# A change to a kernel

A Trainium2 kernel in raw Bass. Each change is traced through the code before it is run; then its result is given, and at the end why.

## The inputs

The reference program's inputs, by name, type and shape:

~~~text
x: float32 [4, 512, 256]
ctx_1024: float32 [4, 512, 256]
itok_BxS2_4_31999: int32 [4, 512]
ctxb_2048x64: float32 [4, 512, 64]
mask_1xS2_bf0: bool [1, 512]
L0_xattn_m_norm_w: float32 [256]
L0_xattn_in_proj_w: float32 [256, 1288]
L0_xattn_conv_w: float32 [768, 4]
L0_xattn_conv_b: float32 [768]
L0_xattn_dt_bias: float32 [8]
L0_xattn_A_log: float32 [8]
L0_xattn_D_skip: float32 [8]
L0_xattn_gnorm_w: float32 [512]
L0_xattn_out_proj_w: float32 [512, 256]
L0_xattn_ca_ln_w: float32 [256]
L0_xattn_ca_ln_b: float32 [256]
L0_xattn_Wq: float32 [256, 256]
L0_xattn_Wk: float32 [256, 256]
L0_xattn_Wv: float32 [256, 256]
L0_xattn_Wo: float32 [256, 256]
L1_xattn_W_q: float32 [256, 128]
L1_xattn_W_k: float32 [256, 128]
L1_xattn_W_v: float32 [256, 128]
L1_xattn_W_o: float32 [128, 256]
L1_xattn_w1: float32 [256, 256]
L1_xattn_b1: float32 [256]
L1_xattn_w2: float32 [256, 256]
L1_xattn_b2: float32 [256]
L2_xattn_q_norm_g: float32 [256]
L2_xattn_q_norm_b: float32 [256]
L2_xattn_kv_norm_g: float32 [256]
L2_xattn_kv_norm_b: float32 [256]
L2_xattn_Wq: float32 [256, 256]
L2_xattn_Wk: float32 [256, 256]
L2_xattn_Wv: float32 [256, 256]
L2_xattn_Wo: float32 [256, 256]
L2_xattn_bo: float32 [256]
L3_xattn_A: float32 [64, 64]
L3_xattn_Bmat: float32 [256, 64]
L3_xattn_Cmat: float32 [64, 256]
L3_xattn_W_in: float32 [256, 256]
L3_xattn_b_in: float32 [256]
L3_xattn_W_qkv: float32 [768, 256]
L3_xattn_b_qkv: float32 [768]
L3_xattn_W_o: float32 [256, 256]
L3_xattn_b_o: float32 [256]
L3_xattn_W_prog: float32 [256, 64]
L3_xattn_b_prog: float32 [256]
L3_xattn_g1: float32 [256]
L3_xattn_beta1: float32 [256]
L3_xattn_g2: float32 [256]
L3_xattn_beta2: float32 [256]
~~~

## The kernel

This version passes the check below. Parts that the changes do not touch are left out, as marked.

~~~python
from contextlib import ExitStack
import numpy as np
import concourse.bass as bass
from concourse import mybir
F32 = mybir.dt.float32
BF16 = mybir.dt.bfloat16
I32 = mybir.dt.int32
ALU = mybir.AluOpType
ACT = mybir.ActivationFunctionType
AX = mybir.AxisListType.X
P = 128
NB = 4
T = 512
D = 256
KD = D // P
# ... lines 16 to 21 stand in the diff
NST = 128
HM = 8
HP = DI // HM
XBC = DI + 2 * NST
XG = XBC // P
# ... lines 27 to 49 left out
QUADS = [(G, q) for G, (c, li, b) in enumerate(STAGES) for q in range(LAYERS[li].quads)]
NQ = len(QUADS)
TURN = NQ // NCH
FIRST_QUAD = [min(i for i, (g, _) in enumerate(QUADS) if g == G) for G in range(NS)]
OCTETS = [(G, w) for G, (c, li, b) in enumerate(STAGES) for w in range(LAYERS[li].quads // 2)]
OCTET_AT = {gw: o for o, gw in enumerate(OCTETS)}
# ... lines 56 to 66 left out
def pack_plan():
    sizes = [
        ("ident", P), ("neghalf", 1), ("inv512", 1),
        ("kvg2", KD), ("kvb2", KD), ("g31", KD), ("b31", KD), ("bk3", KD),
        ("mnorm", KD), ("gnorm", 4), ("convw", XG * CONV), ("convb", XG), ("dtb", HM), ("alog", HM), ("dskip", HM),
# ... lines 72 to 88 left out
PLAN, NPACK = pack_plan()
CUTS = [0] + [PLAN[name][0] for name in ("wk0", "wv0", "inw", "wq0")] + [NPACK]
def after_steps(li):
    step = dict(rd=0, rdT=1, on=2, wo=2, add=3)
# ... lines 93 to 95 left out
    step.update(xT=tp + 1, q=tp + 1, qT=tp + 2, u_hT=tp + 2, u_u=tp + 2, u_out=tp + 3)
# ... lines 97 to 101 left out
for _o, (_G, _w) in enumerate(OCTETS):
# ... lines 103 to 114 left out
def build(nc, x, ctx_in, probs, maskf, pack, kd, vd, out):
    with ExitStack() as stack:
# ... lines 117 to 119 left out
        def sem(name):
            if name not in sems:
                sems[name] = stack.enter_context(nc.semaphore(name))
            return sems[name]
        W = sb("W", [P, NPACK])
        def w(name, parts=None):
            a, n = PLAN[name]
            v = W[:, a:a + n]
            return v if parts is None else v.rearrange("p (k n) -> p k n", k=parts)
# ... lines 129 to 131 left out
        def wide(ap, n):
            return ap.unsqueeze(2).to_broadcast([P, ap.shape[1], n])
# ... lines 134 to 147 left out
        negA = sb("negA", [P, HM])
# ... lines 149 to 167 left out
        keep = UTraw[:, 12 * NT * HM:12 * NT * HM + T]
# ... lines 169 to 172 left out
        xc = [a1.take(XG * T).rearrange("p (g t) -> p g t", g=XG) for _ in range(NB)]
# ... lines 174 to 184 left out
        dts = UTraw[:, 0:12 * NT * HM].rearrange("p (i a h) -> p i a h", i=12, a=NT)
        Hst = SSraw[:, :].rearrange("p (b n) -> p b n", b=NB)
        a2 = Carve(arena[:, rest:17920])
        class Room:
            def __init__(self, at, seg, i):
                self.y, self.y2, self.xdt, self.zt, self.xr, self.xw, uT = (at.take(DI) for _ in range(7))
                self.uT = uT.rearrange("p (k n) -> p k n", k=4)
                self.seg = seg.rearrange("p (h n) -> p h n", h=HM)
                self.BG = sb(f"BG{i}", [P, 2, P])
                self.st = sb(f"stm{i}", [P, 4])
        seg0 = a2.take(HM * P)
        seg1 = a2.take(HM * P)
        rooms = [Room(Carve(W[:, PLAN["wk0"][0]:PLAN["wprog3"][0]]), seg0, 0), Room(a2, seg1, 1)]
        dAm = sb("dAm", [P, HM, P])
        dec = sb("dec", [P, 3, NT, HM])
# ... lines 200 to 216 left out
        ps = stack.enter_context(nc.psum_tensor("ps", [P, 8, 512], F32))
        bank = [[ps[:, 4 * s + i, :] for i in range(4)] for s in range(2)]
# ... lines 219 to 223 left out
        item = [ps[:, 6, :], ps[:, 7, :]]
        def item_of(k, j):
            b, at = divmod(k, NCH)
            return None if at == 0 else (b, 2 * (at - 1) + j)
        def number(bg):
            return bg[0] * XG + bg[1]
# ... lines 230 to 233 left out
        def first_bank(b):
            return bank[0][(b + 1) % NB]
# ... lines 236 to 248 left out
        def _(sp):
# ... lines 250 to 268 left out
            for k in range(NT):
                b, kt = divmod(k, NCH)
# ... lines 271 to 282 left out
            for G, (c, li, b) in enumerate(STAGES):
# ... lines 284 to 290 left out
            for i in range((NCH - 1) * NB):
                sp.wait_ge(sem("o_row"), i + 1)
                c, b = divmod(i, NB)
# ... lines 294 to 299 left out
        def _(pool):
# ... lines 301 to 304 left out
            pool.memset(ones_b[:, :], 1.0).then_inc(sem("zeroed"), 1)
            for i in range(NF):
                ins = pool.memset(xpad[i][:, 0:CONV - 1], 0.0)
            ins.then_inc(sem("zeroed"), 1)
# ... lines 309 to 316 left out
            def sum_probs():
                pool.wait_ge(sem("pb_in"), 16)
                nc.gpsimd.tensor_tensor(pbs, pb[:, :, 0, :], pb[:, :, 1, :], ALU.add).then_inc(sem("mod_pb"), 1)
                for i in range(2, NCH):
                    pool.wait_ge(sem("mod_pb"), i - 1)
                    nc.gpsimd.tensor_tensor(pbs, pbs, pb[:, :, i, :], ALU.add).then_inc(sem("mod_pb"), 1)
            def gate_root(k):
                t = rooms[k % 2].st
# ... lines 325 to 327 left out
                nc.gpsimd.tensor_scalar(t[:, 1:2], t[:, 0:1], 1.0 / DI, 4.0 * EPS, ALU.mult, ALU.add).then_inc(sem("m2_ve"), 1)
# ... lines 329 to 336 left out
            for k in range(NT):
                if k + 2 < NT:
                    c_root(k + 2)
                if k % NCH == NCH - 1 and k + 1 < NT:
# ... lines 341 to 349 stand in the diff
            pool.wait_ge(sem("m_soft"), 19)
            pool.wait_ge(sem("par1"), 16)
            masked_dA(0)
# ... lines 353 to 366 left out
            pool.memset(UT[:, 0, :], 0.0).then_inc(sem("zeroed"), 1)
# ... lines 368 to 383 left out
        def _(act):
# ... lines 385 to 397 left out
            def ctx_keys(k):
                X, s = side[k % 2], k % 2
                act.wait_ge(sem("c_proj"), 4 * k + 2)
                if k >= 2:
                    act.wait_ge(sem(f"c_st{s}"), 32 * (k // 2))
                nc.scalar.copy(KS[s][:, 3:5, :], X[2][:, 0:D].rearrange("p (g n) -> p g n", g=2))
                for g in range(2):
                    nc.scalar.activation(KS[s][:, 5 + g, :], X[2][:, D + g * P:D + (g + 1) * P],
                                         ACT.Identity, bias=col("bk3", g))
            def ctx_values(k):
                act.wait_ge(sem("c_proj"), 4 * k + 3)
                nc.scalar.copy(VS[k % 2][:, 0:384], side[k % 2][0][:, 0:384]).then_inc(sem("c_act"), 1)
            def keep_xT(b):
                act.wait_ge(sem("xt_tp"), 2 * b + 1)
                if b == 0:
                    act.wait_ge(sem("zeroed"), 2)
                nc.scalar.activation(XT[b][:, 0, :], item[0], ACT.Identity, scale=col("mnorm", 0)).then_inc(sem("xt_act"), 1)
            def keep_item(k, j):
                if item_of(k, j) is None:
                    return
                f = number(item_of(k, j))
                act.wait_ge(sem("m_in"), f + 1)
                if f >= NF:
                    act.wait_ge(sem("m_silu"), f - NF + 1)
                g = f % XG
                nc.scalar.copy(xpad[f % NF][:, CONV - 1:], item[j])
                nc.scalar.activation(acc[f % NF], item[j], ACT.Identity, bias=col("convb", g),
                                     scale=col("convw", g * CONV + CONV - 1)).then_inc(sem("m_fa"), 1)
            def silu(k, j):
                if item_of(k, j) is None:
                    return
                f = number(item_of(k, j))
                b, g = divmod(f, XG)
                act.wait_ge(sem("m_fc"), (f + 1) * (CONV - 1))
                if f == (NB - 1) * XG:
                    act.wait_ge(sem("mask_rows"), 16 * 12)
                nc.scalar.activation(xc[b][:, g, :], acc[f % NF], ACT.Silu).then_inc(sem("m_silu"), 1)
            ctx_ev(0)
            for k in range(NT):
                if k:
                    keep_item(k - 1, 1)
                if k + 1 < NT:
                    ctx_ev(k + 1)
# ... lines 441 to 460 stand in the diff
                act.wait_ge(sem("L0_xtp"), b + 1)
                for kk in range(KD):
                    ins = nc.scalar.activation(first_xT_of[b][:, kk, :], first_bank(b)[:, kk * P:(kk + 1) * P], ACT.Identity,
                                               bias=col("lnb0", kk), scale=col("lng0", kk))
                ins.then_inc(sem("L0_xT"), 1)
            def first_qT(b):
# ... lines 467 to 484 stand in the diff
                    elif k >= 2:
# ... lines 486 to 491 stand in the diff
                        act.wait_ge(sem("m_out"), k - 2)
                    nc.scalar.copy(rooms[(k - 1) % 2].uT.rearrange("p k n -> p (k n)"), bank[(k - 1) % 2][1]).then_inc(sem("m_uT"), 1)
                if k < NT:
                    act.wait_ge(sem("m_xr"), k + 1)
                    for h in range(HM):
# ... lines 497 to 503 stand in the diff
                        for b in FIRST_AT[NT - 2]:
                            first_xT(b)
# ... lines 506 to 511 stand in the diff
                                                   scale=dec[:, 1, k, h:h + 1])
                    if k < FT:
                        ins.then_inc(sem("m_xw"), 1)
# ... lines 515 to 521 stand in the diff
                act.wait_ge(sem("m_utp"), NT)
                act.wait_ge(sem("m_out"), NT - 2)
                nc.scalar.copy(rooms[(NT - 1) % 2].uT.rearrange("p k n -> p (k n)"), bank[(NT - 1) % 2][1]).then_inc(sem("m_uT"), 1)
            def picks():
# ... lines 526 to 605 left out
            def weights_of(Q, a):
# ... lines 607 to 610 left out
                nc.scalar.activation(Pr[:, a, :], ps[:, a, :], ACT.Exp, bias=nmax[:, u % 32:u % 32 + 1],
# ... lines 612 to 667 left out
        def _(dve):
            def mask_parts():
                nc.vector.tensor_scalar(m_tmp[:, 0, :], m_row[:, :].bitcast(I32), -1e9, None, ALU.mult).then_inc(sem("mod_dve"), 1)
# ... lines 671 to 680 left out
            def mod_rows():
                dve.wait_ge(sem("mod_mm"), 2)
                nc.vector.tensor_tensor(cm[S3:, :], item[0][S3:S3 + NB, 0:D], w("bprog3")[S3:S3 + NB, :],
                                        ALU.add).then_inc(sem("mod_dve"), 1)
            own = dict(stats=0, sums=0)
            def norm_stats(kind, n, i, src):
# ... lines 687 to 691 left out
                nc.vector.tensor_scalar(st[i][:, 8:9], st[i][:, 7:8], EPS, None, ALU.add).then_inc(sem(f"{kind}_ve"), 1)
            def norm_rows(kind, n, i, src, dst):
                dve.wait_ge(sem(f"{kind}_rs"), n)
                nc.vector.tensor_scalar(dst, src, st[i][:, 6:7], st[i][:, 9:10], ALU.subtract,
                                        ALU.mult).then_inc(sem(f"{kind}_nrm"), 1)
# ... lines 697 to 703 left out
            def ctx_keys(k):
                X, s, kt = side[k % 2], k % 2, k % NCH
                dve.wait_ge(sem("c_proj"), 4 * k + 1)
                if k >= 2:
                    dve.wait_ge(sem(f"c_st{s}"), 32 * (k // 2))
                nc.vector.tensor_tensor(KS[s][:, 0:2, :], X[1][:, 0:256].rearrange("p (g n) -> p g n", g=2),
                                        keep[:, kt * P:(kt + 1) * P].unsqueeze(1).to_broadcast([P, 2, P]), ALU.mult)
                nc.vector.tensor_copy(KS[s][:, 2, :], X[1][:, 256:384]).then_inc(sem("c_keys"), 1)
            def ctx_values(k):
                X, s = side[k % 2], k % 2
                dve.wait_ge(sem("c_proj"), 4 * k + 4)
                nc.vector.tensor_copy(VS[s][:, 384:640], X[1][:, 0:256])
                dve.wait_ge(sem("c_act"), k + 1)
                if k == 0:
                    dve.wait_ge(sem("par_v"), 16)
                nc.vector.tensor_tensor(VS[s][:, 640:896], X[1][:, 256:512], w("bv3"), ALU.add).then_inc(sem("c_dve"), 1)
            def x_square(k):
                b, c = divmod(k, NCH)
# ... lines 722 to 725 left out
                nc.vector.tensor_tensor_reduce(out=NX[:, c, :], in0=RES[:, c * NB + b, :], in1=RES[:, c * NB + b, :],
                                               scale=1.0, scalar=0.0, op0=ALU.mult, op1=ALU.add,
                                               accum_out=stx[:, 0, b, c:c + 1]).then_inc(sem("x_ss"), 1)
                if c == NCH - 1:
                    dve.wait_ge(sem("x_ss"), k + 1)
                    nc.vector.tensor_scalar(stx[:, 1, b, :], stx[:, 0, b, :], 1.0 / D, EPS, ALU.mult,
                                            ALU.add).then_inc(sem("x_ve"), 1)
            def x_rows(b):
                dve.wait_ge(sem("x_rs"), b + 1)
                for c in range(NCH):
                    ins = nc.vector.tensor_scalar(NX[:, c, :], RES[:, c * NB + b, :], stx[:, 2, b, c:c + 1], None, ALU.mult)
                ins.then_inc(sem("x_nrm"), 1)
            def keep_xT(b):
                dve.wait_ge(sem("xt_tp"), 2 * b + 2)
                nc.vector.tensor_scalar(XT[b][:, 1, :], item[1], col("mnorm", 1), None, ALU.mult).then_inc(sem("xt_dve"), 1)
            def conv(k, j):
                if item_of(k, j) is None:
                    return
                f = number(item_of(k, j))
                g = f % XG
                dve.wait_ge(sem("m_fa"), f + 1)
                for i in range(CONV - 1):
                    if i:
                        dve.wait_ge(sem("m_fc"), f * (CONV - 1) + i)
                    nc.vector.scalar_tensor_tensor(acc[f % NF], xpad[f % NF][:, i:i + T], col("convw", g * CONV + i),
                                                   acc[f % NF], ALU.mult, ALU.add).then_inc(sem("m_fc"), 1)
            def out_weights():
                dve.wait_ge(sem("par1"), 16)
                for k in range(4):
                    ins = nc.vector.tensor_scalar(w("outw", 4)[:, k, :], w("outw", 4)[:, k, :], col("gnorm", k), None, ALU.mult)
                ins.then_inc(sem("weights"), 1)
            def late_weights():
                dve.wait_ge(sem("par_late"), 16)
                nc.vector.tensor_scalar(at2[0:S3, 0:S3], W[0:S3, PLAN["at3"][0]:PLAN["at3"][0] + S3], 0.5, None, ALU.mult)
                nc.vector.tensor_scalar(bq3[:, :], w("bq3"), L3.scale, None, ALU.mult)
                nc.vector.tensor_scalar(half16q[:, :], w("half16"), L1.scale, None, ALU.mult)
                nc.vector.tensor_copy(cm[0:S3, :], W[0:S3, PLAN["cmat3"][0]:PLAN["cmat3"][0] + D]).then_inc(sem("weights"), 1)
            d = lambda k: dts[:, k, :, :]
            def time_steps(b):
                dve.wait_ge(sem("m_dt0"), b + 1)
                ins = nc.vector.tensor_tensor(dts[:, 0, b::NB, :], item[0][:, 0:NCH * HM].rearrange("p (c h) -> p c h", c=NCH),
                                              w("dtb").unsqueeze(1).to_broadcast([P, NCH, HM]), ALU.add)
                ins.then_inc(sem("m_dt"), 1)
            def softplus_front():
                dve.wait_ge(sem("m_dt"), NB)
# ... lines 771 to 777 stand in the diff
                nc.vector.reciprocal(d(9), d(4)).then_inc(sem("m_soft"), 1)
                dve.wait_ge(sem("m_soft"), 5)
                nc.vector.tensor_tensor(d(5), d(3), d(9), ALU.mult).then_inc(sem("m_soft"), 1)
                dve.wait_ge(sem("m_soft"), 6)
# ... lines 782 to 790 stand in the diff
                nc.vector.scalar_tensor_tensor(d(10), d(8), 2.0, d(1), ALU.mult, ALU.add).then_inc(sem("m_soft"), 1)
                dve.wait_ge(sem("m_exp"), 2)
                nc.vector.tensor_scalar(negA[:, :], negA[:, :], -1.0, None, ALU.mult).then_inc(sem("m_exp"), 1)
                dve.wait_ge(sem("m_exp"), 3)
                dve.wait_ge(sem("m_soft"), 18)
                nc.vector.tensor_tensor(d(11), d(10), negA[:, :].unsqueeze(1).to_broadcast([P, NT, HM]),
                                        ALU.mult).then_inc(sem("m_soft"), 1)
# ... lines 798 to 802 left out
            nc.vector.tensor_scalar(keep, keep.bitcast(I32), -1.0, 1.0, ALU.mult, ALU.add)
# ... lines 804 to 806 left out
            dve.wait_ge(sem("zeroed"), 2)
            for k in range(NT):
                b, at = divmod(k, NCH)
                if k == NCH:
                    mod_rows()
                if at == 1:
# ... lines 813 to 819 stand in the diff
                    conv(k - 1, 1)
# ... lines 821 to 830 stand in the diff
                    x_rows(b + 1)
                else:
                    ctx_values(k)
                    if b + 1 < NB:
# ... lines 835 to 850 stand in the diff
                    late_weights()
                if k == NT - 1:
                    first_rows(0)
                    first_rows(1)
                if k < NT:
# ... lines 856 to 861 stand in the diff
                        dve.wait_ge(sem("m_H"), k - 1)
# ... lines 863 to 877 stand in the diff
                    nc.vector.scalar_tensor_tensor(RES[:, k - 1, :], bank[(k - 1) % 2][0][:, 0:D],
                                                   rooms[(k - 1) % 2].st[:, 2:3], RES[:, k - 1, :],
                                                   ALU.mult, ALU.add).then_inc(sem("m_x1"), 1)
                if k == NT - 1:
                    first_stats(2)
                    first_stats(3)
# ... lines 884 to 904 stand in the diff
            def last_sum():
                dve.wait_ge(sem("m2_rs"), NT)
                dve.wait_ge(sem("m_out"), NT)
                nc.vector.scalar_tensor_tensor(RES[:, NT - 1, :], X[0][:, 0:D], q.st[:, 2:3], RES[:, NT - 1, :],
                                               ALU.mult, ALU.add).then_inc(sem("m_x1"), 1)
# ... lines 910 to 917 left out
            def add(dst, src, other, name, n):
                nc.vector.tensor_tensor(dst, src, other, ALU.add).then_inc(sem(name), 1)
                dve.wait_ge(sem(name), n)
            def add_more(dst, src, other):
                own["sums"] += 1
                add(dst, src, other, "row_sum", own["sums"])
            def chain_of(o, b):
# ... lines 925 to 939 left out
                else:
                    nc.vector.tensor_copy(rdw.rearrange("p (h n) -> p h n", h=8), wide(rden[:, :], 32)).then_inc(sem("rdw"), 1)
# ... lines 942 to 944 left out
                if l.dh == 16:
                    nc.vector.tensor_tensor(oT[i][:, wq, :], ov[o % 2][:, 0:P], X[:, D:D + P], ALU.mult).then_inc(sem("on"), 1)
                else:
                    nc.vector.tensor_tensor(oT[i][:, 0:2, :].rearrange("p a n -> p (a n)"), ov[o % 2], X[:, D:],
                                            ALU.mult).then_inc(sem("on"), 1)
# ... lines 950 to 953 left out
                yield step["add"]
                dve.wait_ge(sem(f"{l.name}_op"), n)
                if li == 0:
                    add(row, res, X[:, D:2 * D], "x2", n)
                if li == 1:
                    add(row, row, X[:, D:2 * D], "x3", n)
# ... lines 960 to 966 left out
                if li == 2:
                    nc.vector.tensor_tensor(orows[i], X[:, D:2 * D], w("bo2"), ALU.add).then_inc(sem("L2_pre"), 1)
# ... lines 969 to 977 left out
            def silu_step(c, j):
                n = c * P + j
                dve.wait_ge(sem("r_th"), n + 1)
                nc.vector.scalar_tensor_tensor(R2[0:S3, j + 1, :], th3[:, :], 1.0, psR[0:S3, NB * j:NB * (j + 1)],
                                               ALU.add, ALU.mult).then_inc(sem("r_r"), 1)
                if j == P - 1:
# ... lines 984 to 986 left out
                    nc.vector.scalar_tensor_tensor(SS[0:S3, c * P:(c + 1) * P, :], R2[0:S3, 1:, :], 0.5,
                                                   UT[:, c * P + 1:(c + 1) * P + 1, :], ALU.mult, ALU.add
# ... lines 989 to 1001 left out
            def keep_odd_values(Q):
# ... lines 1003 to 1008 left out
                nc.vector.scalar_tensor_tensor(ov[o % 2][:, 0:P], psT[:, 0:P], col("half16", 1), ov[o % 2][:, 0:P], ALU.mult,
                                               ALU.add).then_inc(sem("u_cv"), 1)
# ... lines 1011 to 1043 left out
            nc.vector.tensor_scalar(R2[0:S3, 0, :], R2[0:S3, 0, :], 0.5, None, ALU.mult).then_inc(sem("e_half"), 1)
            for i in range((NCH - 1) * NB):
                dve.wait_ge(sem("o_mm"), (i | 1) + 1)
                nc.vector.tensor_tensor(RES[:, i, :], RES[:, i, :], early_out(i), ALU.add).then_inc(sem("o_row"), 1)
            dve.wait_ge(sem("e_r"), P)
            nc.vector.tensor_tensor(SS[0:S3, T - P:, :], R2[0:S3, 1:, :], UT[:, T - P + 1:, :], ALU.add).then_inc(sem("e_half"), 1)
            for b in range(NB):
                dve.wait_ge(sem("o_mm"), (NCH - 1) * NB + b + 1)
                row = RES[:, (NCH - 1) * NB + b, :]
                nc.vector.tensor_tensor(row, row, ps[:, b, 0:D], ALU.add).then_inc(sem("o_row"), 1)
        @block.tensor
        def _(pe):
            mm = nc.tensor.matmul
# ... lines 1057 to 1061 left out
            def proj_T(dst, wname, src, n):
                for g in range(n):
                    for kk in range(KD):
                        ins = mm(dst[:, g * P:(g + 1) * P], w(wname, KD)[:, kk, g * P:(g + 1) * P], src[:, kk, :],
                                 start=kk == 0, stop=kk == KD - 1)
                return ins
            def proj(dst, wname, src, n, parts=KD, at_col=0):
                for kk in range(parts):
                    ins = mm(dst, src[:, kk, :], w(wname, parts)[:, kk, at_col:at_col + n], start=kk == 0, stop=kk == parts - 1)
# ... lines 1071 to 1081 left out
            def ctx_keys(k):
                X, s = side[k % 2], k % 2
                pe.wait_ge(sem("c_ev"), k + 1)
                if k >= 2:
                    pe.wait_ge(sem("c_dve"), k - 1)
                if k == 0:
                    pe.wait_ge(sem("par_k"), 16)
                proj_T(X[1][:, 0:256], "wk0", cT[s][0], 2)
                proj_T(X[1][:, 256:384], "wk1", cT[s][0], 1).then_inc(sem("c_proj"), 1)
                proj_T(X[2][:, 0:256], "wk2", cT[s][1], 2)
                proj_T(X[2][:, 256:512], "wk3", cT[s][2], 2).then_inc(sem("c_proj"), 1)
            def ctx_values(k):
                X, s = side[k % 2], k % 2
                if k == 0:
                    pe.wait_ge(sem("par_v"), 16)
                proj(X[0][:, 0:256], "wv0", cT[s][0], 256)
                proj(X[0][:, 256:384], "wv1", cT[s][0], 128).then_inc(sem("c_proj"), 1)
                pe.wait_ge(sem("c_keys"), k + 1)
                proj(X[1][:, 0:256], "wv2", cT[s][1], 256)
                proj(X[1][:, 256:512], "wv3", cT[s][2], 256).then_inc(sem("c_proj"), 1)
            def items(k, j):
                b, at = divmod(k, NCH)
                if at == 0:
                    if k:
                        pe.wait_ge(sem("m_fa"), b * XG + j - 1)
                    if k == NCH and j == 0:
                        pe.wait_ge(sem("mod_dve"), 7)
                    pe.wait_ge(sem("x_nrm"), b + 1)
                    for c in range(NCH):
                        ins = nc.tensor.transpose(item[j][:, c * P:(c + 1) * P], NX[:, c, j * P:(j + 1) * P], ident)
                    ins.then_inc(sem("xt_tp"), 1)
                    return
                f = number(item_of(k, j))
                if at == 1:
                    pe.wait_ge(sem("xt_act"), b + 1)
                    if j or b == 0:
                        pe.wait_ge(sem("par1"), 16)
                    pe.wait_ge(sem("xt_dve"), b + 1)
                else:
                    pe.wait_ge(sem("m_fa"), f - 1)
                    if at == 2 and j == 0:
                        pe.wait_ge(sem("m_dt"), b + 1)
                    if k == 3 and j == 0:
                        pe.wait_ge(sem("mod_pmT"), 1)
                g = f % XG
                for kk in range(KD):
                    ins = mm(item[j], inw[:, kk, DI + g * P:DI + (g + 1) * P], XT[b][:, kk, :], start=kk == 0, stop=kk == KD - 1)
                ins.then_inc(sem("m_in"), 1)
            def time_steps(b):
                pe.wait_ge(sem("m_fa"), b * XG + 1)
                for c in range(NCH):
                    for kk in range(KD):
                        ins = mm(item[0][:, c * HM:(c + 1) * HM], XT[b][:, kk, c * P:(c + 1) * P], inw[:, kk, DI + XBC:],
                                 start=kk == 0, stop=kk == KD - 1)
                ins.then_inc(sem("m_dt0"), 1)
            ctx_turn(0)
# ... lines 1138 to 1147 stand in the diff
                    pe.wait_ge(sem("m_fa"), 3)
                    pe.wait_ge(sem("mod_pb"), NCH - 1)
                    for b in range(NB):
                        ins = mm(item[0][0:S3, b:b + 1], pbs[:, b, :], w("inv512"), start=True, stop=True)
                    ins.then_inc(sem("mod_mm"), 1)
                if k == 3:
                    pe.wait_ge(sem("m_fa"), 5)
                    a = PLAN["wprog3"][0]
# ... lines 1156 to 1166 stand in the diff
                pe.wait_ge(sem("pre_nrm"), b + 1)
                turn(first_bank(b)[:, 0:D], first_nrm[b], KD).then_inc(sem("L0_xtp"), 1)
            def first_q(b):
                pe.wait_ge(sem("L0_xT"), b + 1)
                proj_T(first_bank(b)[:, D:], "wq0", first_xT_of[b], L0.groups).then_inc(sem("L0_q"), 1)
# ... lines 1172 to 1177 stand in the diff
                part = slice(c * P, (c + 1) * P)
                xs = xc[b]
                if k < NT:
                    pe.wait_ge(sem("m_dAm"), k + 1)
                    if k >= 2:
                        pe.wait_ge(sem("m_uT"), k - 1)
                        pe.wait_ge(sem("m_x1"), k - 1)
                        pe.wait_ge(sem("m_H" if k < FT + 2 else "m_zs"), k - 1)
                    for i in range(2):
                        ins = mm(X[1 + i], w("tri_gt"), dAm[:, 4 * i:4 * i + 4, :].rearrange("p h n -> p (h n)"),
                                 start=True, stop=True)
                    ins.then_inc(sem("m_rows"), 1)
                    if k < NB:
# ... lines 1191 to 1202 stand in the diff
                if k < NT:
# ... lines 1204 to 1210 stand in the diff
                    pe.wait_ge(sem("m_xr"), k + 1)
                    for kk in range(KD):
                        ins = mm(X[3], XT[b][:, kk, part], inw[:, kk, 0:DI], start=kk == 0, stop=kk == KD - 1)
                    ins.then_inc(sem("m_z"), 1)
                if k:
                    pe.wait_ge(sem("m_uT"), k)
# ... lines 1217 to 1223 stand in the diff
                        first_q(b)
                    pe.wait_ge(sem("m_zs"), NT - 1)
                if k < NT:
                    pe.wait_ge(sem("m_M"), 2 * k + 2)
                    pe.wait_ge(sem("m_xdt"), k + 1)
                    for h in range(HM):
                        ins = mm(X[2][:, h * HP:(h + 1) * HP], r.seg[:, h, :], r.xdt[:, h * HP:(h + 1) * HP], start=True,
                                 stop=True)
                    ins.then_inc(sem("m_intra"), 1)
                    if k < FT:
                        pe.wait_ge(sem("m_xw"), k + 1)
                        pe.wait_ge(sem("m_zs"), k + 1)
                        mm(X[3], r.BG[:, 0, :], r.xw, start=True, stop=True).then_inc(sem("m_state"), 1)
            pe.wait_ge(sem("m_x1"), NT - 1)
            pe.wait_ge(sem("mask_rows"), 16 * 12)
            for b in FIRST_AT[NT - 1]:
                first_turn(b)
# ... lines 1241 to 1247 stand in the diff
                proj(bank[(NT - 1) % 2][0][:, 0:D], "outw", rooms[(NT - 1) % 2].uT, D, 4).then_inc(sem("m_out"), 1)
            def queries(kind, l, n, b, step, freed=None):
                i = b % 2
                yield step["tp"]
# ... lines 1252 to 1262 left out
            def chain_of(o, b):
# ... lines 1264 to 1271 left out
                elif G < 2:
                    pe.wait_ge(sem("L0_qT"), NB)
                else:
# ... lines 1275 to 1277 left out
                    elif p + 1 < NCH:
# ... lines 1279 to 1308 left out
                for kk in range(KD):
                    ins = mm(X[0:S3, 0:P], w("bmat3", KD)[:, kk, :], hT[i][:, kk, :], start=kk == 0, stop=kk == KD - 1)
                ins.then_inc(sem("u_u"), 1)
                if c + 1 < NCH:
# ... lines 1313 to 1319 stand in the diff
            def last_preload(part):
                a3 = PLAN["at3"][0]
                weight = W[0:S3, a3:a3 + S3]
                at = (NCH - 1) * P
                if part == 0:
                    pe.wait_ge(sem("r_last"), NCH - 1)
                    pe.wait_ge(sem("u_out"), NB * NCH - 1)
                    mm(psR[0:S3, :], weight, UT[:, at:at + P, :].rearrange("p t b -> p (t b)"),
                       start=True, stop=True, skip_group_check=True).then_inc(sem("e_pre"), 1)
                else:
                    pe.wait_ge(sem("u_out"), NB * NCH)
                    mm(psR[0:S3, NB:].rearrange("p (t b) -> p t b", b=NB)[:, :, NB - 1], weight, UT[:, at + 1:at + P, NB - 1],
                       start=False, stop=True, skip_group_check=True)
            def early_outs(h):
                for i in EARLY_OUT.get(h, ()):
                    c, b = divmod(i, NB)
# ... lines 1336 to 1340 left out
                    mm(early_out(i), SS[:, c * P:(c + 1) * P, b], cm[:, :], start=True, stop=True).then_inc(sem("o_mm"), 1)
            def state_step(c, j, by_32=False):
# ... lines 1343 to 1349 left out
                if by_32:
                    for r in range(0, S3, 32):
                        ins = mm(psR[r:r + 32, NB * j:NB * (j + 1)], at2[:, r:r + 32], R2[:, j, :], start=False, stop=True,
                                 skip_group_check=True)
                    ins.then_inc(sem("r_z"), 1)
                else:
                    mm(psR[:, NB * j:NB * (j + 1)], at2[:, :], R2[:, j, :], start=False, stop=True,
                       skip_group_check=True).then_inc(sem("r_z"), 1)
            def scores(Q):
# ... lines 1359 to 1369 left out
                for g in range(4):
                    rows = slice(32 * g, 32 * g + 32)
                    ins = mm(ps[:, g, :], qT[b][rows, q, :], Ks[G % 4][rows, l.key_group(q), :], start=True, stop=l is not L0)
                if l is L0:
                    for g in range(4):
                        rows = slice(32 * g, 32 * g + 3)
                        ins = mm(ps[:, g, :], ones_b[rows, :], m_rows[rows, :], start=False, stop=True)
# ... lines 1377 to 1387 left out
            def values(Q):
# ... lines 1389 to 1395 left out
                for kt in range(NCH):
                    for g in range(4):
                        first = l.key_group(q) * P + 32 * g
                        ins = mm(psT[32 * g:32 * g + 32, 0:P], Vs[G % 4][:, kt, first:first + 32],
# ... lines 1400 to 1437 left out
            for j in range(P):
                if j:
                    pe.wait_ge(sem("e_r"), j)
                mm(psR[0:S3, NB * j:NB * (j + 1)], W[0:S3, a3:a3 + S3], R2[0:S3, j, :], start=False, stop=True,
# ... lines 1442 to 1444 left out
            for b in range(NB):
                mm(ps[:, b, 0:D], SS[:, T - P:, b], cm[:, :], start=True, stop=True).then_inc(sem("o_mm"), 1)
def kernel(**inputs):
# ... lines 1448 to 1500 left out
    for name, (first, n) in PLAN.items():
# ... lines 1502 to 1517 left out
~~~

## The check

Each version is built for the chip and then run in the instruction-level simulator with its race detector on. The run must end, and the outputs must be finite and agree with the reference within bounds. A version can fail by a data race, a semaphore race, a deadlock, NaN or inf, wrong values, a read of memory that it has not written, or a refusal by the build. The simulator fills memory that was never written with NaN and refuses most reads of bytes that still belong to an earlier tile.

## Change 1, to the kernel above

~~~diff
--- before.py
+++ after.py
@@ -16,6 +16,8 @@
 NCH = T // P
 NT = NB * NCH
 FT = (NCH - 1) * NB
+Z_AT = [2 * k - min(k, NB) for k in range(NT + 1)]
+Y_AT = [4 * k - 2 * min(k, NB) for k in range(NT + 1)]
 FIRST_AT = {NT - 2: (0, 1), NT - 1: (2, 3)}
 EPS = 1e-5
 DI = 512
@@ -341,9 +343,6 @@
                     x_root(k // NCH + 1)
                 if k == 0:
                     sum_probs()
-                if k == 4:
-                    pool.wait_ge(sem("mod_mm"), 1)
-                    pool.memset(Hst[:, :, :], 0.0).then_inc(sem("zeroed"), 1)
             def masked_dA(k):
                 nc.gpsimd.tensor_tensor(dAm[:, :, :], w("tri_le").unsqueeze(1).to_broadcast([P, HM, P]),
                                         wide(dts[:, 11, k, :], P), ALU.mult).then_inc(sem("m_dAm"), 1)
@@ -441,20 +440,23 @@
                 if k == 3:
                     act.wait_ge(sem("mod_mm"), 1)
                     nc.scalar.copy(pmT[:, :], item[0][0:S3, 0:NB]).then_inc(sem("mod_pmT"), 1)
-                if k:
-                    silu(k - 1, 0)
-                ctx_keys(k)
-                if k % NCH == 0:
-                    keep_xT(k // NCH)
-                keep_item(k, 0)
-                if k:
-                    silu(k - 1, 1)
-                ctx_values(k)
                 if k == NT - 2:
                     act.wait_ge(sem("m_soft"), 3)
                     nc.scalar.activation(dts[:, 3, :, :], dts[:, 2, :, :], ACT.Exp).then_inc(sem("m_exp"), 1)
                     nc.scalar.activation(negA[:, :], w("alog"), ACT.Exp).then_inc(sem("m_exp"), 1)
-            keep_item(NT - 1, 1)
+                if k:
+                    silu(k - 1, 0)
+                if k == NT - 1:
+                    keep_item(k, 0)
+                    keep_item(k, 1)
+                ctx_keys(k)
+                if k % NCH == 0:
+                    keep_xT(k // NCH)
+                if k < NT - 1:
+                    keep_item(k, 0)
+                if k:
+                    silu(k - 1, 1)
+                ctx_values(k)
             silu(NT - 1, 0)
             silu(NT - 1, 1)
             def first_xT(b):
@@ -467,18 +469,22 @@
                 act.wait_ge(sem("L0_q"), b + 1)
                 nc.scalar.activation(qT[b][:, 0:L0.quads, :].rearrange("p q n -> p (q n)"), first_bank(b)[:, D:2 * D], ACT.Copy,
                                      scale=L0.scale).then_inc(sem("L0_qT"), 1)
-            act.wait_ge(sem("m_decs"), 1)
-            nc.scalar.activation(dec[:, :, :, :].rearrange("p g k n -> p (g k n)"), bank[0][0][:, 0:3 * NT * HM],
-                                 ACT.Exp).then_inc(sem("m_dec"), 1)
+            def decays():
+                act.wait_ge(sem("m_decs"), 1)
+                nc.scalar.activation(dec[:, :, :, :].rearrange("p g k n -> p (g k n)"), item[0][:, 0:3 * NT * HM],
+                                     ACT.Exp).then_inc(sem("m_dec"), 1)
             for k in range(NT):
                 r, X = rooms[k % 2], bank[k % 2]
-                if k < NT:
+                def intra_weights():
                     act.wait_ge(sem("m_rows"), 2 * k + 1)
                     if k >= 2:
                         act.wait_ge(sem("m_intra"), k - 1)
                     for i in range(2):
                         ins = nc.scalar.activation(r.seg[:, 4 * i:4 * i + 4, :].rearrange("p g n -> p (g n)"), X[1 + i], ACT.Exp)
                     ins.then_inc(sem("m_E"), 1)
+                if k < NT:
+                    if k:
+                        intra_weights()
                     act.wait_ge(sem("m_rows"), 2 * k + 2)
                     if 2 <= k < FT + 2:
                         act.wait_ge(sem("m_state"), k - 1)
@@ -486,6 +492,9 @@
                         act.wait_ge(sem("m_intra"), k - 1)
                     nc.scalar.copy(r.BG[:, 0, :], X[0][:, 0:NST])
                     nc.scalar.copy(r.xr, X[3]).then_inc(sem("m_xr"), 1)
+                    if k == 0:
+                        intra_weights()
+                        decays()
                 if k:
                     act.wait_ge(sem("m_utp"), k)
                     if k >= 3:
@@ -497,7 +506,7 @@
                         ins = nc.scalar.activation(r.y2[:, h * HP:(h + 1) * HP], r.xr[:, h * HP:(h + 1) * HP], ACT.Identity,
                                                    scale=col("dskip", h))
                     ins.then_inc(sem("m_xD"), 1)
-                    act.wait_ge(sem("m_z"), 2 * k + 2)
+                    act.wait_ge(sem("m_z"), Z_AT[k + 1])
                     nc.scalar.activation(r.zt, X[3], ACT.Tanh, scale=0.5).then_inc(sem("m_zt"), 1)
                     if k == NT - 1:
                         act.wait_ge(sem("par_late"), 16)
@@ -506,6 +515,8 @@
                         for b in FIRST_AT[NT - 2]:
                             first_qT(b)
                     if k < FT:
+                        if k == 0:
+                            act.wait_ge(sem("m_dec"), 1)
                         act.wait_ge(sem("m_xdt"), k + 1)
                     for h in range(HM if k < FT else 0):
                         ins = nc.scalar.activation(r.xw[:, h * HP:(h + 1) * HP], r.xdt[:, h * HP:(h + 1) * HP], ACT.Identity,
@@ -515,7 +526,7 @@
                     if k == NT - 1:
                         for b in FIRST_AT[k]:
                             first_xT(b)
-                    act.wait_ge(sem("m_y"), 4 * k + 4)
+                    act.wait_ge(sem("m_y"), Y_AT[k + 1])
                     nc.scalar.activation(r.y2, r.y, ACT.Square, accum_out=r.st[:, 0:1]).then_inc(sem("m2_ss"), 1)
             act.wait_ge(sem("weights"), 2)
             def keep_last_uT():
@@ -771,7 +782,7 @@
                 nc.vector.tensor_scalar(d(1), d(0), 0.0, None, ALU.max).then_inc(sem("m_soft"), 2)
                 dve.wait_ge(sem("m_soft"), 2)
                 nc.vector.scalar_tensor_tensor(d(2), d(1), -2.0, d(0), ALU.mult, ALU.add).then_inc(sem("m_soft"), 1)
-            def softplus():
+            def softplus_series():
                 dve.wait_ge(sem("m_exp"), 1)
                 nc.vector.tensor_scalar(d(4), d(3), 2.0, None, ALU.add).then_inc(sem("m_soft"), 1)
                 dve.wait_ge(sem("m_soft"), 4)
@@ -782,9 +793,13 @@
                 nc.vector.tensor_tensor(d(6), d(5), d(5), ALU.mult).then_inc(sem("m_soft"), 1)
                 dve.wait_ge(sem("m_soft"), 7)
                 nc.vector.tensor_scalar(d(7), d(6), 1.0 / 19, None, ALU.mult).then_inc(sem("m_soft"), 1)
-                for n, q in enumerate((17, 15, 13, 11, 9, 7, 5, 3)):
+                series(0, 4)
+            def series(a, b):
+                for n, q in tuple(enumerate((17, 15, 13, 11, 9, 7, 5, 3)))[a:b]:
                     dve.wait_ge(sem("m_soft"), n + 8)
                     nc.vector.scalar_tensor_tensor(d(7), d(7), 1.0 / q, d(6), ALU.add, ALU.mult).then_inc(sem("m_soft"), 1)
+            def softplus():
+                series(4, 8)
                 dve.wait_ge(sem("m_soft"), 16)
                 nc.vector.scalar_tensor_tensor(d(8), d(7), 1.0, d(5), ALU.add, ALU.mult).then_inc(sem("m_soft"), 1)
                 dve.wait_ge(sem("m_soft"), 17)
@@ -813,7 +828,10 @@
                     keep_xT(b)
                 if at == 2:
                     time_steps(b)
-                ctx_keys(k)
+                if k == NT - 2:
+                    softplus_front()
+                if k < NT - 1:
+                    ctx_keys(k)
                 if k + 2 < NT:
                     ctx_norm(k + 2)
                 if k:
@@ -821,10 +839,13 @@
                 if k == 3:
                     mask_parts()
                 if k == NT - 2:
-                    softplus_front()
+                    softplus_series()
                 if k == NT - 1:
                     softplus()
+                    ctx_keys(k)
                 conv(k, 0)
+                if k == NT - 1:
+                    conv(k, 1)
                 if at == NCH - 1 and b + 1 < NB:
                     x_square(NCH * (b + 1) + at)
                     ctx_values(k)
@@ -835,16 +856,13 @@
                         x_square(NCH * (b + 1) + at)
                 if k == NT // 2:
                     out_weights()
-            conv(NT - 1, 1)
-            dve.wait_ge(sem("zeroed"), 3)
-            dve.wait_ge(sem("m_dec"), 1)
             def first_stats(b):
                 norm_stats("pre", b + 1, b % 2, RES[:, b, :])
             def first_rows(b):
                 norm_rows("pre", b + 1, b % 2, RES[:, b, :], first_nrm[b])
             hv = lambda a: a.rearrange("p (h n) -> p h n", h=HM)
             for k in range(NT):
-                r, X, b = rooms[k % 2], bank[k % 2], k % NB
+                r, X, (c, b) = rooms[k % 2], bank[k % 2], divmod(k, NB)
                 if k == 1:
                     dve.wait_ge(sem("m_silu"), NB * XG)
                 if k == NT // 2:
@@ -856,6 +874,8 @@
                     dve.wait_ge(sem("m_xr"), k + 1)
                     nc.vector.tensor_tensor(r.BG[:, 1, :], X[0][:, P:2 * P], w("tri_le"), ALU.mult).then_inc(sem("m_M"), 1)
                     dve.wait_ge(sem("m_M"), 2 * k + 1)
+                    if k == 0:
+                        dve.wait_ge(sem("m_E"), 1)
                     nc.vector.tensor_tensor(r.seg, r.seg, r.BG[:, 1, :].unsqueeze(1).to_broadcast([P, HM, P]),
                                             ALU.mult).then_inc(sem("m_M"), 1)
                     if 2 <= k < FT + 2:
@@ -863,15 +883,19 @@
                     elif k >= 2:
                         dve.wait_ge(sem("m_intra"), k - 1)
                     nc.vector.tensor_tensor(hv(r.xdt), hv(r.xr), wide(dts[:, 10, k, :], HP), ALU.mult).then_inc(sem("m_xdt"), 1)
-                    dve.wait_ge(sem("m_z"), 2 * k + 1)
                     if k >= 2:
                         dve.wait_ge(sem("m_utp"), k - 1)
-                    nc.vector.tensor_tensor(hv(r.y), hv(X[1]), wide(dec[:, 0, k, :], HP), ALU.mult).then_inc(sem("m_y"), 1)
+                    if c:
+                        if k == NB:
+                            dve.wait_ge(sem("m_dec"), 1)
+                        dve.wait_ge(sem("m_z"), Z_AT[k] + 1)
+                        nc.vector.tensor_tensor(hv(r.y), hv(X[1]), wide(dec[:, 0, k, :], HP), ALU.mult).then_inc(sem("m_y"), 1)
                     dve.wait_ge(sem("m_zt"), k + 1)
                     nc.vector.scalar_tensor_tensor(r.zt, r.zt, 1.0, X[3], ALU.add, ALU.mult).then_inc(sem("m_zs"), 1)
-                    dve.wait_ge(sem("m_y"), 4 * k + 1)
                     dve.wait_ge(sem("m_xD"), k + 1)
-                    nc.vector.tensor_tensor(r.y, r.y, r.y2, ALU.add).then_inc(sem("m_y"), 1)
+                    if c:
+                        dve.wait_ge(sem("m_y"), Y_AT[k] + 1)
+                        nc.vector.tensor_tensor(r.y, r.y, r.y2, ALU.add).then_inc(sem("m_y"), 1)
                 if k:
                     dve.wait_ge(sem("m2_rs"), k)
                     dve.wait_ge(sem("m_out"), k)
@@ -884,21 +908,25 @@
                     first_rows(2)
                     first_rows(3)
                 if k < NT:
-                    dve.wait_ge(sem("m_y"), 4 * k + 2)
+                    if c:
+                        dve.wait_ge(sem("m_y"), Y_AT[k] + 2)
                     dve.wait_ge(sem("m_intra"), k + 1)
-                    nc.vector.tensor_tensor(r.y, r.y, X[2], ALU.add).then_inc(sem("m_y"), 1)
-                    dve.wait_ge(sem("m_y"), 4 * k + 3)
+                    nc.vector.tensor_tensor(r.y, r.y if c else r.y2, X[2], ALU.add).then_inc(sem("m_y"), 1)
+                    dve.wait_ge(sem("m_y"), Y_AT[k + 1] - 1)
                     dve.wait_ge(sem("m_zs"), k + 1)
                     nc.vector.tensor_tensor(r.y, r.y, r.zt, ALU.mult).then_inc(sem("m_y"), 1)
-                    if k < FT:
+                    if 0 < c < NCH - 1:
                         dve.wait_ge(sem("m_xw"), k + 1)
                         nc.vector.tensor_tensor(hv(r.xdt), hv(Hst[:, b, :]), wide(dec[:, 2, k, :], HP), ALU.mult).then_inc(sem("m_Hd"), 1)
                     if k == NT - 2:
                         first_stats(0)
                     if k == NT - 2:
                         first_stats(1)
-                    if k < FT:
-                        dve.wait_ge(sem("m_Hd"), k + 1)
+                    if c == 0:
+                        dve.wait_ge(sem("m_state"), k + 1)
+                        nc.vector.tensor_copy(Hst[:, b, :], X[3]).then_inc(sem("m_H"), 1)
+                    elif k < FT:
+                        dve.wait_ge(sem("m_Hd"), k - NB + 1)
                         dve.wait_ge(sem("m_state"), k + 1)
                         nc.vector.tensor_tensor(Hst[:, b, :], r.xdt, X[3], ALU.add).then_inc(sem("m_H"), 1)
             q, X = rooms[(NT - 1) % 2], bank[(NT - 1) % 2]
@@ -1138,10 +1166,15 @@
             for k in range(NT):
                 if k + 1 < NT:
                     ctx_turn(k + 1)
+                if k == NT - 1:
+                    items(k, 0)
+                    items(k, 1)
                 ctx_keys(k)
-                items(k, 0)
+                if k < NT - 1:
+                    items(k, 0)
                 ctx_values(k)
-                items(k, 1)
+                if k < NT - 1:
+                    items(k, 1)
                 if k % NCH == 1:
                     time_steps(k // NCH)
                 if k == 2:
@@ -1156,11 +1189,11 @@
                     mm(item[0][S3:S3 + NB, 0:D], pmT[:, :], W[0:S3, a:a + D], start=True, stop=True).then_inc(sem("mod_mm"), 1)
             pe.wait_ge(sem("c_act"), NT)
             pe.wait_ge(sem("c_dve"), NT - 1)
-            pe.wait_ge(sem("zeroed"), 3)
+            pe.wait_ge(sem("m_fa"), NB * XG - 1)
             pe.wait_ge(sem("weights"), 1)
             pe.wait_ge(sem("m_soft"), 19)
             for q, name in enumerate(("tri_le", "tri_gt", "ones")):
-                ins = mm(bank[0][0][:, q * NT * HM:(q + 1) * NT * HM], w(name), dts[:, 11, :, :].rearrange("p a h -> p (a h)"),
+                ins = mm(item[0][:, q * NT * HM:(q + 1) * NT * HM], w(name), dts[:, 11, :, :].rearrange("p a h -> p (a h)"),
                          start=True, stop=True)
             ins.then_inc(sem("m_decs"), 1)
             def first_turn(b):
@@ -1172,6 +1205,7 @@
             for k in range(NT):
                 r, X = rooms[k % 2], bank[k % 2]
                 if k == 1:
+                    pe.wait_ge(sem("m_dec"), 1)
                     pe.wait_ge(sem("c_dve"), NT)
                     pe.wait_ge(sem("m_fa"), NB * XG)
                 c, b = divmod(min(k, NT - 1), NB)
@@ -1191,12 +1225,10 @@
                         pe.wait_ge(sem("m_silu"), XG * (k + 1))
                     for g in range(4):
                         nc.tensor.transpose(X[3][:, g * P:(g + 1) * P], xs[:, g, part], ident)
-                    if k == 0:
-                        pe.wait_ge(sem("m_dec"), 1)
                     nc.tensor.transpose(X[0][:, 0:P], xs[:, 4, part], ident)
                     mm(X[0][:, P:2 * P], xs[:, 4, part], xs[:, 5, part], start=True, stop=True).then_inc(sem("m_rows"), 1)
                 def turn_last_rows():
-                    pe.wait_ge(sem("m_y"), 4 * k)
+                    pe.wait_ge(sem("m_y"), Y_AT[k])
                     turn(bank[(k - 1) % 2][1], rooms[(k - 1) % 2].y, 4).then_inc(sem("m_utp"), 1)
                 if 0 < k <= FT:
                     turn_last_rows()
@@ -1204,7 +1236,7 @@
                     pe.wait_ge(sem("m_E"), k + 1)
                     if c:
                         pe.wait_ge(sem("m_H"), k - NB + 1)
-                    mm(X[1], xs[:, 5, part], Hst[:, b, :], start=True, stop=True).then_inc(sem("m_z"), 1)
+                        mm(X[1], xs[:, 5, part], Hst[:, b, :], start=True, stop=True).then_inc(sem("m_z"), 1)
                 if k > FT:
                     turn_last_rows()
                 if k < NT:
@@ -1217,7 +1249,7 @@
                     proj(bank[(k - 1) % 2][0][:, 0:D], "outw", rooms[(k - 1) % 2].uT, D, 4).then_inc(sem("m_out"), 1)
                 if k == NT - 1:
                     pe.wait_ge(sem("weights"), 2)
-                    pe.wait_ge(sem("m_y"), 4 * (NT - 2) + 3)
+                    pe.wait_ge(sem("m_y"), Y_AT[NT - 1] - 1)
                     for b in FIRST_AT[NT - 2]:
                         first_turn(b)
                     for b in FIRST_AT[NT - 2]:
@@ -1241,7 +1273,7 @@
             for b in FIRST_AT[NT - 1]:
                 first_q(b)
             def last_turn():
-                pe.wait_ge(sem("m_y"), 4 * NT)
+                pe.wait_ge(sem("m_y"), Y_AT[NT])
                 turn(bank[(NT - 1) % 2][1], rooms[(NT - 1) % 2].y, 4).then_inc(sem("m_utp"), 1)
             def last_out():
                 pe.wait_ge(sem("m_uT"), NT)
@@ -1313,7 +1345,7 @@
                     yield from queries("pre", L0, n + NB, b, next_steps(NEXT, 7), ("u_out", n))
             def preload(c):
                 a3 = PLAN["at3"][0]
-                pe.wait_ge(sem("zeroed"), 4)
+                pe.wait_ge(sem("zeroed"), 3)
                 pe.wait_ge(sem("u_out"), NB * (c + 1))
                 mm(psR, W[0:S3, a3:a3 + P], UT[:, c * P:(c + 1) * P, :].rearrange("p t b -> p (t b)"),
                    start=True, stop=True, skip_group_check=True)
~~~

### Trace

1. Hunks in order.
 - Z_AT, Y_AT: new count tables for m_z and m_y.
 - Pool: Hst memset, its mod_mm wait and one zeroed increment are removed.
 - Act context loop: negA/Exp moved up at k=14; at k=15 both keep_items precede ctx_keys (item[0], item[1], xpad, acc, m_fa).
 - Act main loop: the dec Exp becomes `decays()`, reads item[0] and runs in trip 0; `intra_weights` follows the xr copy at k=0; new m_z, m_y and m_dec waits.
 - DVE context loop: softplus is split in three; ctx_keys(15) moves later, conv(15,1) earlier; zeroed and m_dec waits are removed.
 - DVE main loop: c==0 skips the state term, takes y2 directly and copies X[3] into Hst; m_Hd is renumbered.
 - PE: items(15,*) move first; decs go to item[0]; the m_dec wait moves to k==1; the X[1] matmul runs only for c>0; waits are renumbered; preload waits zeroed 3.

2. Count tables. NB=4, NT=16, FT=12. Z_AT = 0,1,2,3,4,6,8,...,28. For k<4 PE raises m_z once (the z product), afterwards twice, X[1] first. Act's `Z_AT[k + 1]` is 1 at k=0, 6 at k=4 and 28 at k=15. DVE's `Z_AT[k] + 1` at k=4 is 5, the X[1] product. Y_AT = 0,2,4,6,8,12,...,56. For c==0 DVE raises m_y twice, then four times. At k=4 its waits are 9, 10 and 11 (`Y_AT[5]-1`), matching the increments. PE's `Y_AT[NT - 1] - 1` = 51 is the third of trip 14, as 59 was under the old count. Exact.

3. zeroed. The remaining increments are ones_b, xpad and UT, so 3 is the UT memset. The other printed waits ask for 2. They agree.

4. Hst without memset: is it read before being written? PE's `mm(X[1], xs[:, 5, part], Hst[:, b, :]` now stands under `if c:` behind `m_H >= k-NB+1`; at k=4 that is 1, the copy of k=0, b=0. The Hd read needs 0<c<3, so k=4..11, after the same engine's copies and m_H waits in earlier trips. m_H still totals 12. m_Hd is raised at k=4 first, and the wait `k - NB + 1` is 1; at k=11 it is 8. Matched.

5. The memset waited for mod_mm, which guarded earlier contents of that memory. The copy waits `m_state >= 1`, raised by a PE matmul far behind mod_mm's; the Trainium skill's TensorE page says matmuls complete in program order, and DVE itself waited `mod_mm` 2 in mod_rows. Ordered.

6. xdt reuse at k=2: DVE waits m_H 1. The copy of k=0 waited m_state 1, whose matmul waited m_xw 1 (Act's read) and follows the intra matmul. Both readers are done.

7. y and y2. For c==0 `nc.vector.tensor_tensor(r.y, r.y if c else r.y2, X[2]` follows `m_xD >= k+1` and `m_intra >= k+1`. Act's Square overwrites y2 only after `Y_AT[k+1]`, the trip's last m_y. The rewrite of r.y at k+2 follows m_utp and m2_rs. One PSUM operand per instruction, which DVE allows. Dropping the zero term leaves the value unchanged.

8. X[1] for c==0: its last reader is Act's Exp. PE keeps `pe.wait_ge(sem("m_E"), k + 1)` outside `if c`, so the later turn into that bank is ordered after it.

9. decs in item[0]. item[0] is ps bank 6, which is also bank[1][2]; item[1] is bank 7, bank[1][3]. The last item in bank 6 is k=15, j=0: b=3, at=3, g=4, f=22. PE waits `NB * XG - 1` = 23, exactly Act's f=22 evacuation. time_steps read bank 6 earlier, covered by m_soft 19. Act may still read bank 7 for f=23, a different bank. Trip 0 uses banks 0 to 3. Trip 1 writes bank 6 after `m_dec` 1 and bank 7 after `m_fa` 24. Clean.

10. dec readers. Act's xw scale waits m_dec at k==0; DVE's first dec read at k==4 waits m_dec. 384 columns fit one bank.

11. Trip 0 order. PE issues rows, then transposes, with no wait on m_E between. Act waits m_rows 2, copies xr, then runs intra_weights, m_E 1, then decays on m_decs, already issued by PE. PE then gets m_E 1 and m_xr 1. DVE's seg multiply used to rely on m_xr following Exp; that order flips at k=0, and `dve.wait_ge(sem("m_E"), 1)` is added. No cycle: xdt, z, zt, zs, xw, state, copy each wait on something issued earlier.

12. Is X[0] free at k=0 without the m_dec wait? The dec read no longer lives in bank 0, and PE waits c_act 16 and c_dve 15 first. Closed. The removed DVE waits before the main loop guarded Hst and dec, covered in steps 4 and 10; DVE's first main-loop writes follow m_xr 1, behind all context matmuls.

13. softplus split. m_soft: front reaches 3, series start 4 to 8, `series(0, 4)` waits 8..11 and reaches 12, `series(4, 8)` waits 12..15 and reaches 16, the tail 19. Act's Exp at k=14 waits m_soft 3; DVE's front needs m_dt 4, from time_steps(3) at the top of the same trip, whose PE part ran at k=13 behind m_fa 19. DVE does not need Act's later k=14 work before that. No cycle.

14. Trip 15. PE items(15,0) waits m_fa 21 (Act's trip 14), items(15,1) waits 22, Act's first action in trip 15. Act: silu(14,0) needs m_fc 63 from DVE trip 14; keep_item(15,*) need m_in 23 and 24; ctx_keys needs PE's next work. DVE does conv(14,1), softplus, then ctx_keys(15), giving c_keys 16 for PE. Act's silu(14,1) needs m_fc 66, already issued. No cycle from these.

15. Can keep_item(15,1) wait on its own queue? f=23 waits `m_silu >= 24 - NF`, and only f=0..20, 21 silus, precede it on Act. NF=3 or more is needed; the old order put 22 before it. NF's definition is left out, so the printed lines do not settle this; nothing printed fixes NF at 2. With NF of 3 or more, the m_silu wait also protects xpad and acc.

16. Forecast. Every recounted wait agrees, and each removed guard has a replacement. The riskiest new access is the decs write into bank 6 shared with trip 1, closed by `m_fa` 23 before and `m_dec` at k==1 after. The residual risk is a hang if NF is 2. A pass is expected.

Verdict before the run: it passes the check (chance of passing: 84 in 100).

### Result

The version passed the check.

## Why change 1 passed

A near version failed with a data race:

~~~text
RaceCondition: Single-core race (core 0)
READ(dec) without proper synchronization with prior op WRITE(dec) which is Activation instruction #229, but this READ is only synchronized with Activation instructions through #228.
Prior Instruction I-1037 : ACT Activation wait:S[m_decs]>=1 out=[dt.float32@dec_set:[[384, 128], [1, 384]]] in=[dt.float32@ps_set+3072:[[4096, 128], [1, 384]], 0, 1, 0] func=ActivationFunctionType.Exp  update:S[m_dec]++1
Current Instruction I-1050 : ACT Activation wait:S[m_xdt]>=1 out=[dt.float32@W_set+2760:[[14896, 128], [1, 64]]] in=[dt.float32@W_set+1224:[[14896, 128], [1, 64]], 0, dt.float32@dec_set+128:[[384, 128], [1, 1]], 0] func=ActivationFunctionType.Identity 
~~~

From that version to this one:

~~~diff
--- before.py
+++ after.py
@@ -516,4 +516,6 @@
                             first_qT(b)
                     if k < FT:
+                        if k == 0:
+                            act.wait_ge(sem("m_dec"), 1)
                         act.wait_ge(sem("m_xdt"), k + 1)
                     for h in range(HM if k < FT else 0):
~~~

The weak point is Act's own read of `dec`. `decays()` writes `dec` on Act in trip 0, and the same trip's `r.xw` activations read it through `scale=dec[:, 1, k, h:h + 1]`. Program order between two activations on Act is not accepted as ordering. The rule comes from the message. The Trainium skill's VectorE page supports it: a ScalarE accumulator output used as the next op's `scale` was measured stale without a semaphore.

The near version lacks only `if k == 0: act.wait_ge(sem("m_dec"), 1)`. Its message names I-1037, the Exp that raises `m_dec`, and I-1050, which waits only on `m_xdt` and reads `dec_set+128`. That is `dec[:, 1, 0, 0]`, since 16 * 8 = 128. Act was known complete through #228, and the Exp is #229.

Before the change, DVE's `dve.wait_ge(sem("m_dec"), 1)` stood ahead of its whole main loop, so any `m_xdt` increment implied that `dec` was finished. Now DVE waits for `m_dec` only under `if k == NB`, and `m_xdt` 1 carries nothing about `dec`. The new Act wait restores the order, and it serves later trips too.

Whether the near version's pair goes stale on a chip, with other activations in between, is not run.

The trace in hindsight. The forecast was right. Step 10 decided it: "Act's xw scale waits m_dec at k==0" is the line whose absence fails. Step 12 says that the removed DVE wait guarded `dec`; neither step says that it had been a cover for Act's own read. Step 16 ranked the bank 6 write as riskiest instead, and that access is closed as stated.



Step 15 depended on NF, which is not printed; the pass settles that no hang occurs there. Step 14's `m_fc` values 63 and 66 assume CONV is 4, also not printed. Step 5 rests on the left-out layout of `SSraw`; the pass settles it for the simulator.

To carry over. When a wait is moved later on one engine, list what its later increments used to imply for other engines. That includes the engine which wrote the buffer and reads it back as a scale operand.
